# A change to a kernel

A Trainium2 kernel in raw Bass. Each change is traced through the code before it is run; then its result is given, and at the end why.

## The inputs

From the reference program:

~~~python
kernel_name = 'mk_xattn_seq_d2_seqx_r4_0f86f0'
~~~

The reference program's inputs, by name, type and shape:

~~~text
x: float32 [4, 512, 512]
ctx_2048: float32 [4, 64, 512]
mask_BxS2_bf1: bool [4, 64]
mask_BxS2_ik0: int32 [4, 64]
L0_xattn_ln1_w: float32 [512]
L0_xattn_ln1_b: float32 [512]
L0_xattn_q_w: float32 [512, 512]
L0_xattn_q_b: float32 [512]
L0_xattn_k_w: float32 [512, 512]
L0_xattn_k_b: float32 [512]
L0_xattn_v_w: float32 [512, 512]
L0_xattn_v_b: float32 [512]
L0_xattn_cproj_w: float32 [512, 512]
L0_xattn_cproj_b: float32 [512]
L0_xattn_ln2_w: float32 [512]
L0_xattn_ln2_b: float32 [512]
L0_xattn_fc_w: float32 [512, 2048]
L0_xattn_fc_b: float32 [2048]
L0_xattn_proj_w: float32 [2048, 512]
L0_xattn_proj_b: float32 [512]
L1_xattn_q_w: float32 [512, 512]
L1_xattn_q_b: float32 [512]
L1_xattn_kv_w: float32 [512, 1024]
L1_xattn_kv_b: float32 [1024]
L1_xattn_out_w: float32 [512, 512]
L1_xattn_out_b: float32 [512]
L1_xattn_postnorm_w: float32 [512]
L1_xattn_mlp_w1: float32 [512, 2048]
L1_xattn_mlp_b1: float32 [2048]
L1_xattn_mlp_w2: float32 [2048, 512]
L1_xattn_mlp_b2: float32 [512]
~~~

## The kernel

This version passes the check below. Parts that the changes do not touch are left out, as marked.

~~~python
from contextlib import ExitStack
import concourse.bass as bass
from concourse import mybir
F32 = mybir.dt.float32
F32R = mybir.dt.float32r
U8 = mybir.dt.uint8
I32 = mybir.dt.int32
ACT = mybir.ActivationFunctionType
ALU = mybir.AluOpType
AX_X = mybir.AxisListType.X
ds = bass.ds
P = 128
B, S, D = 4, 512, 512
C = 64
H, HD = 16, 32
INNER = 4 * D
KT = D // P
TT = S // P
# ... lines 19 to 24 left out
PRING = 5
NGRP = INNER // D
NCH = D // P
FC1_BANK = (0, 1, 2, 0)
HALF = TT // 2
PAIRS = HG // 2
ONE = 1
class Layer:
    def __init__(self, index, mlp_units, att_units):
        self.index = index
        self.units = att_units
        self.before = mlp_units
# ... lines 37 to 39 left out
NSTEP = len(STEPS)
# ... lines 41 to 48 left out
def fillers(c, last):
    if c < 2:
        names = (f"Q{c + 2}", f"K{c + 2}", f"KC{c + 2}")
    else:
        names = () if last else (f"nQ{c - 2}", f"nK{c - 2}", f"nKC{c - 2}")
    turns = c == 1 and not last
# ... lines 55 to 61 stand in the diff
    for c in range(G):
        turn = [(TURN + 0.5, 1, f"R{c + 1}")] if c + 1 < G else [] if last else [(TURN + 0.5, 1, "nR0")]
# ... lines 64 to 75 stand in the diff
    n = (lambda *us: []) if last else (lambda *us: [f"n{u}" for u in us])
    out = ["Q2", "V"] + p(0) + ["Q3"]
# ... lines 78 to 86 left out
def use0(u, kind=None):
    return FIRST0.index(u) if kind is None else BEGIN0[kind] + UNITS0[kind].index(u)
def since(b, per, n):
# ... lines 90 to 101 stand in the diff
    j, t = STEPS[i % NSTEP]
    return t in (1, 3) or (t == TT and j % 2 == 0)
# ... lines 104 to 109 left out
STACK = 16 * 13
def stack_count(c):
# ... lines 112 to 118 stand in the diff
            return es.enter_context(nc.sbuf_tensor(name, shape, dt))
        started = []
        def sem(name):
            started.append(es.enter_context(nc.semaphore(name)))
            return started[-1]
        bank = [es.enter_context(nc.psum_tensor(f"bank{i}", [P, 512], F32)) for i in range(8)]
        W = sb("W", [P, 4, 2, KT, D], F32R)
        raw = sb("raw", [P, 2, D], F32)
        ident = sb("ident", [P, P], F32)
# ... lines 128 to 141 left out
        FA = sb("FA", [P, max(NF_ATT, NF_MLP)], F32)
        def cut(arena, sizes):
            o, parts = 0, []
# ... lines 145 to 149 left out
        nT = rows_[0:H, 0:2 * P].rearrange("p (s n) -> p s n", s=2)
# ... lines 151 to 156 left out
        xT = xT_.rearrange("p (h k n) -> p h k n", h=2, k=KT)
# ... lines 158 to 164 left out
        tok_, ct_, pf_, sg_, oa_, nm_, qt_, kt_ = cut(FA, [
            TT * D, D, PRING * S, 2 * S, KT * S, 4 * 16, 2 * S, 2 * NK])
        qt = qt_.bitcast(F32R).rearrange("p (h n) -> p h n", h=2)
        kt = kt_.bitcast(F32R).rearrange("p (h n) -> p h n", h=2)
        pf = pf_.rearrange("p (r n) -> p r n", r=PRING)
# ... lines 170 to 175 stand in the diff
        nm_main, nm_ctx, nm = nm_[:, 0:16], nm_[:, 16:32], nm_[:, 32:48]
        xT0_, cT0_, qg_, KB_, VB_, kk_, KM_, first_, PT_, aT_ = cut(RA, [
            2 * KT * S, 2 * KT * P, 2 * 2 * S, 2 * G * HG * C, 2 * G * PAIRS * P, 2 * G * C,
            B * HG * C, P, 2 * PAIRS * 2 * S, 2 * KT * S])
# ... lines 180 to 197 left out
        yT_, g_, *ahead_ = cut(RA, [2 * KT * B * S, 2 * 4 * S] + 3 * [HALF * D])
        yT = yT_.rearrange("p (b h k n) -> p b h k n", b=B, h=2, k=KT)
        gs = g_.rearrange("p (h r n) -> p h r n", h=2, r=4)
        acc_, nt_ = cut(FA, [B * TT * D, TT * D])
        nt_ = nt_.rearrange("p (r t n) -> p r t n", r=2, t=HALF)
        nt, gf = nt_[:, 0, :, :], nt_[:, 1, :, :]
# ... lines 204 to 209 stand in the diff
        par_loaded = sem("par_loaded")
# ... lines 211 to 214 left out
        x_loaded = sem("x_loaded")
        c_loaded = sem("c_loaded")
# ... lines 217 to 219 left out
        pb_full = sem("pb_full")
        pb_free = sem("pb_free")
        act_out = sem("act_out")
# ... lines 223 to 241 left out
        xres_loaded = sem("xres_loaded")
# ... lines 243 to 248 stand in the diff
        w0_loaded = [sem(f"w0_loaded{i}") for i in range(4)]
# ... lines 250 to 267 left out
        acc_added = sem("acc_added")
# ... lines 269 to 283 left out
        def tokens(t):
            return t.rearrange("b (t p) d -> p b t d", p=P)
# ... lines 286 to 321 left out
        def wait_apart(eng, *waits):
            for sem_, v in waits:
                eng.wait_ge(sem_, v)
            eng.sem_inc(passed, 1)
        block = es.enter_context(nc.Block())
        @block.sync
        def _(sp):
            def inputs0(nb):
                sp.dma_start(tok0, tokens(x)[:, ds(nb, 1), :, :]).then_inc(tok_loaded, 16)
# ... lines 331 to 339 left out
            sp.dma_start(mask2, mask_int.rearrange("(o b) c -> o (b c)", o=1)).then_inc(mask_loaded, 16)
# ... lines 341 to 360 left out
            def attention0():
                src, dst = tokens(x), tokens(x1)
                def residual(b, t):
                    sp.dma_start(res0[:, t:t + 1, :], src[:, ds(b, 1), t:t + 1, :]).then_inc(res_loaded, 16)
                def store(b, t):
                    sp.dma_start(dst[:, ds(b, 1), t:t + 1, :], res0[:, t:t + 1, :]).then_inc(stored, 16)
                def batch(b, kind):
                    if kind != REAR:
                        wait_apart(sp, (pb0_full, since(b, USES0, BEGIN0[kind] - 2)))
                        inputs0(b + 1)
                    for t in range(TT):
                        if kind != FRONT:
                            sp.wait_ge(pb0_free, since(b, USES0, use0(f"pO{t}", kind) + 1))
                            store(b - 1, t)
                            wait_apart(sp, (stored, since(b, 64, 16 * (t + 1) - 64)))
                        residual(b, t)
                        if kind == REAR and t == 0:
                            wait_apart(sp, (w0_qo, 2 * KT + ONE))
                            for q in range(4):
                                tokens_ahead(LAYERS[0], q)
                    if kind == REAR:
                        for t in range(TT):
                            sp.wait_ge(pb0_free, since(b, USES0, use0(f"O{t}", kind) + 1))
                            store(b, t)
# ... lines 385 to 387 left out
                with sp.Fori(1, B - 1) as b:
# ... lines 389 to 395 stand in the diff
                def parts(x, nb, c):
                    for half in range(2):
                        wait_apart(sp, (stacked[c % 2][half], at(0, nb, STACK, stack_count(c - 2) if c >= 2 else 0)))
                    sp.dma_start((q_parts, k_parts)[x][c % 2], (qt, kt)[x].bitcast(F32)).then_inc(parted[x][c % 2], 16)
                def stack(nb, c, half, xs=(0, 1)):
                    to = stacked[c % 2][half]
                    heads = slice(2 * half, 2 * half + 2)
                    for x in xs:
                        dst_, src_, order_ = ((QS, q_parts, (0, 0, 1)), (KS, k_parts, (0, 1, 0)))[x]
                        wait_apart(sp, (parted[x][c % 2], at(0, nb, 32, 16 * (c // 2 + 1))))
                        rows_of = src_[c % 2].rearrange("(j p) h n -> p j h n", p=HD)
                        for r, part in enumerate(order_):
                            sp.dma_start(dst_[r * HD:(r + 1) * HD, c % 2, heads, :].bitcast(F32),
                                         rows_of[:, heads, part, :]).then_inc(to, 16)
# ... lines 410 to 413 left out
                def max_row(nb, c):
                    sp.dma_start(QS[ROWMAX:ROWMAX + 1, c % 2, :, :].rearrange("o j (q n) -> o (j q) n", n=P).bitcast(F32),
                                 nT[:, c % 2, :].bitcast(F32)).then_inc(maxed[c % 2], 16)
                def residual(b):
                    sp.dma_start(tok, src[:, ds(b, 1), :, :]).then_inc(xres_loaded, 16)
                def batch(b, last):
# ... lines 420 to 432 left out
                    for c in range(G):
# ... lines 434 to 440 left out
                        if last and c == G - 1:
                            wait_apart(sp, (pb_full, at(0, b, USES, use1(f"R{G - 1}", last) + 1)),
                                       (parted[0][1], at(0, b, 32, 32)), (parted[1][1], at(0, b, 32, 32)))
                            for q in range(2):
                                tokens_ahead(LAYERS[1], q)
# ... lines 446 to 452 stand in the diff
                            parts(0, nb, nc_)
                        sums(HG * c)
                        if ahead:
                            pair(0, (0,))
                            wait_apart(sp, (pb_free, at(0, b, USES, use1(f"{pre}KC{nc_}", last) + 1)))
                            parts(1, nb, nc_)
                        sums(HG * c + 1)
                        if not (last and c == G - 1):
                            u = f"R{c + 1}" if c + 1 < G else "nR0"
                            wait_apart(sp, (pb_free, at(0, b, USES, use1(u, last) + 1)))
# ... lines 463 to 474 left out
                    for t in range(TT):
                        wait_apart(sp, (pb_free, at(0, b, USES, use1(f"O{t}", last) + 1)))
                        sp.dma_start(dst[:, ds(b, 1), t:t + 1, :], tok[:, t:t + 1, :]).then_inc(stored1, 16)
                for b in range(B):
                    sp.wait_ge(layer_stored[b], 16 + ONE)
                sp.dma_start(brow[:, :], w["out_b"].partition_broadcast(P)).then_inc(brow_loaded, 16)
                sp.wait_ge(rows_set, 16 * 8 + ONE)
                for c in range(2):
                    sp.wait_ge(pb_free, use1(f"nQ{c}", first=True) + 1 + ONE)
                    parts(0, 0, c)
# ... lines 485 to 487 left out
                    sp.wait_ge(pb_free, use1(f"nKC{c}", first=True) + 1 + ONE)
# ... lines 489 to 494 stand in the diff
                    batch(b, False)
                batch(B - 1, True)
            def first_inputs1():
# ... lines 498 to 503 stand in the diff
                    for rows_of, n, src in ((QS[ROWMASK:ROWMASK + 1, slot, :, :], S, ones),
                                            (KS[ROWMASK:ROWMASK + 1, slot, :, 0:S], S, zeros),
                                            (KS[ROWMAX:ROWMAX + 1, slot, :, 0:S], S, ones),
                                            (KS[ROWMAX:ROWMAX + 1, slot, :, S:NK], C, ones)):
                        sp.dma_start(rows_of.bitcast(F32), src[:, 0:n].unsqueeze(1).to_broadcast([1, HG, n]))\
                            .then_inc(rows_set, 16)
            def mlp(L):
                if L.index == 0:
# ... lines 512 to 531 left out
                else:
# ... lines 533 to 538 left out
                    onto(1)
                    onto(2)
# ... lines 541 to 549 stand in the diff
                                 acc_[:, b * TT * D:(b + 1) * TT * D].rearrange("p (t d) -> p t d", d=D))\
                        .then_inc(layer_stored[b], 16)
# ... lines 552 to 555 left out
            for b in range(B):
                sp.wait_ge(layer_stored[b], 32 + ONE)
        @block.gpsimd
        def _(pool):
            pool.sem_inc(ident_ready, ONE)
            pool.memset(ident[:], 0.0).then_inc(ident_ready, 1)
# ... lines 562 to 620 left out
            def mlp_group_weights(L, g):
# ... lines 622 to 627 left out
                elif g == 0:
                    pool.wait_ge(pb_full, at(0, B - 1, USES, use1("KC3", True) + 1))
                elif g == 1 and L.index == 0:
                    pool.wait_ge(pb0_full, since(B - 1, USES0, use0("O3", REAR) + 1))
                elif g == 1:
                    pool.wait_ge(pb_full, at(0, B - 1, USES, use1("O3", True) + 1))
                else:
                    pool.wait_ge(a_full, base(L, NGRP * TT) + (g - 1) * B * TT + ONE)
# ... lines 636 to 669 left out
                def batch(b, kind, more=()):
                    if kind != FRONT:
                        residual(b, 1)
                    for c in range(1, G):
                        if c == G - 1 and kind != REAR:
                            spread(b + 1, b)
                        probs(b, c)
                        if kind == FRONT and c == 1:
                            weights_lo(1)
                        for _ in range(2):
                            next(more, None) if more else None
                    if kind != REAR:
                        probs(b + 1, 0)
                    else:
                        residual(b, 0)
# ... lines 685 to 695 left out
            def attention1():
                def batch(b, last):
                    more = mlp_group_weights(LAYERS[1], 0) if last else None
                    for n in range(BSTEP):
                        m, r = C if STEPS[n % NSTEP][1] == TT else P, n % PRING
                        if lo_by_pool(n):
                            wait_apart(pool, (p_exp, at(0, b, BSTEP, n + 1)))
                            pool.tensor_tensor(pl[0:m, r, :], pf[0:m, r, :], ph[0:m, r, :].bitcast(F32),
                                               ALU.subtract).then_inc(p_lo_pool, 1)
                        elif not hi_by_act(n):
                            wait_apart(pool, (p_exp, at(0, b, BSTEP, n + 1)), (pv_step, at(0, b, BSTEP, n - PRING + 1)))
                            pool.tensor_scalar(ph[0:m, r, :], pf[0:m, r, :], 1.0, 0.0,
                                               ALU.mult, ALU.add).then_inc(p_hi, 1)
                        if last and n >= 2 * NSTEP and n % 5 == 0:
                            next(more, None)
                        t, at_t = divmod(n - 3 * NSTEP, TT + 1)
                        if t >= 0 and at_t == 2:
                            wait_apart(pool, (xres_loaded, at(0, b, 16, 16)))
                            pool.tensor_tensor(tok[:, t, :], tok[:, t, :], brow[:, :], ALU.add).then_inc(xres_biased, 1)
                    if last:
                        for _ in more:
                            pass
# ... lines 718 to 733 left out
        def _(act):
# ... lines 735 to 752 left out
            def attention0():
# ... lines 754 to 798 left out
                def p_hi_(b, c):
                    act.wait_ge(o0_full, since(b, G, c - 1))
                    for a in range(PAIRS):
                        act.wait_ge(pt_full, since(b, 2 * G, 2 * c + a + 1))
                        act.activation(PT[:, c % 2, a, 0, :], bank[4 + a][:, :], ACT.Copy).then_inc(pt_hi, 1)
# ... lines 804 to 807 left out
                def batch(b, kind):
                    ahead = kind != REAR
                    if kind != FRONT:
                        o_hi_(b, G - 1, 1)
                    exp(b, 1)
                    q_hi(b, "Q2", kind, b)
                    p_hi_(b, 0)
                    if ahead:
                        sqrt(b + 1)
                        act.activation(cols[:, NPAR + 3:NPAR + 4], cols[:, NPAR:NPAR + 1], ACT.Exp)
                    values(b, kind)
                    q_hi(b, "Q3", kind, b)
                    p_hi_(b, 1)
                    if ahead:
                        context(b, kind)
                    exp(b, 2)
                    if ahead:
                        turned(b + 1, b, 0, kind)
                        turned(b + 1, b, 1, kind)
                        keys_hi(b + 1, b, kind)
                        turned(b + 1, b, 2, kind)
                    p_hi_(b, 2)
                    exp(b, 3)
                    if ahead:
                        turned(b + 1, b, 3, kind)
                    else:
                        sqrt_mlp(LAYERS[0], 0)
                    if kind != FRONT:
                        act.wait_ge(pb0_full, since(b, USES0, use0("pO3", kind) + 1))
                    o_hi_(b, 0)
                    o_hi_(b, 1)
                    if ahead:
                        q_hi(b, "nQ0", kind, b + 1)
                        exp(b + 1, 0)
                    else:
                        turned_mlp(LAYERS[0], 0, 0, 2)
                        turned_mlp(LAYERS[0], 0, 1, 3)
                    p_hi_(b, 3)
                    o_hi_(b, 2)
                    if ahead:
                        q_hi(b, "nQ1", kind, b + 1)
                    else:
                        o_hi_(b, 3)
                        turned_mlp(LAYERS[0], 0, 2, 2)
                        turned_mlp(LAYERS[0], 0, 3, 3)
                def weights_hi(i):
                    act.wait_ge(w0_loaded[i], 16 + ONE)
                    for k in range(KT):
                        act.activation(W[:, (1, 2, 0, 3)[i], 0, k, :], first_w[i][:, k, :], ACT.Copy).then_inc(w0_hi, 1)
# ... lines 857 to 872 left out
                batch(0, FRONT)
# ... lines 874 to 879 stand in the diff
                    act.wait_ge(pb_full, at(0, b, USES, n + 1))
                    return bank[n % 2]
                def hi(b, u, last=False, first=False):
                    kind = u.lstrip("n")
                    if kind[0] in "QK":
                        c = int(kind[-1])
                        own = b + 1 if u[0] == "n" and not first else b
# ... lines 887 to 896 stand in the diff
                        if not first:
# ... lines 898 to 900 left out
                    elif kind[0] == "Q":
                        act.activation(qt[:, 0, :], src[:, :], ACT.Identity, bias=par("q_b1", int(kind[1:])))\
                            .then_inc(act_out, 1)
                        return
                    else:
                        o, n = (S, C) if kind[1] == "C" else (0, S)
                        act.activation(kt[:, 0, o:o + n], src[:, 0:n], ACT.Identity, bias=par("k_b1", int(kind[-1])))\
                            .then_inc(act_out, 1)
                        return
                    act.activation(dst, src, ACT.Copy).then_inc(act_out, 1)
                def batch(b, last):
                    def exp(n):
# ... lines 913 to 927 left out
                        act.activation(pf[0:m, r, :], src, ACT.Exp, scale=SCALE1).then_inc(p_exp, 1)
# ... lines 929 to 933 left out
                    for c in range(G):
                        at_step = {s0 + n: u for s0, n, u in fillers(c, last)}
# ... lines 936 to 947 left out
                    def as_hi_(k):
                        if k == 0:
                            wait_apart(act, (pv_step, at(0, b, BSTEP, BSTEP)))
                        wait_apart(act, (pb_free, at(0, b, USES, use1(f"B{k}", last) + 1)))
# ... lines 952 to 964 left out
                    else:
# ... lines 966 to 971 left out
                        for u in range(2, 4):
# ... lines 973 to 979 stand in the diff
            def mlp(L):
                b1 = col["fc_b" if L.index == 0 else "mlp_b1"]
                def batch(b, g, ahead):
                    def gelu(i):
                        n = base(L, NGRP * NCH) + g * B * NCH + i
# ... lines 985 to 995 stand in the diff
                    gelu(3)
                    if ahead:
                        turned_mlp(L, b + 1, 2)
                        turned_mlp(L, b + 1, 3)
# ... lines 1000 to 1007 stand in the diff
            attention1()
            mlp(LAYERS[1])
        @block.vector
        def _(dve):
# ... lines 1012 to 1036 left out
            def norm_stats(L, nb):
                before = applied(L, 2 * nb - 1) if nb else 4 * B * L.index
                for h in range(2):
                    q = 2 * nb + h
                    dve.wait_ge(nt_loaded[q % 4], 16 * (2 * L.index + q // 4 + 1) + ONE)
# ... lines 1042 to 1075 left out
            def split_lo(dst, src, hi, sem_):
                dve.tensor_tensor(dst, src, hi.bitcast(F32), ALU.subtract).then_inc(sem_, 1)
# ... lines 1078 to 1102 left out
            def attention0():
# ... lines 1104 to 1256 left out
                batch(0, FRONT)
# ... lines 1258 to 1272 stand in the diff
                        t = int(kind[1:])
                        m = C if t == TT else P
                        split_lo(VP[0:m, t, :, HD:2 * HD], src[0:m, :].rearrange("p (h d) -> p h d", h=H),
                                 VP[0:m, t, :, 0:HD], pb_free)
                    elif kind[0] == "Q":
                        dve.scalar_tensor_tensor(out=qt[:, 1, :], in0=src[:, :], scalar=par("q_b1", int(kind[1:])),
                                                 in1=qt[:, 0, :].bitcast(F32), op0=ALU.add,
                                                 op1=ALU.subtract).then_inc(pb_free, 1)
                    else:
                        o, n = (S, C) if kind[1] == "C" else (0, S)
                        dve.scalar_tensor_tensor(out=kt[:, 1, o:o + n], in0=src[:, 0:n], scalar=par("k_b1", int(kind[-1])),
                                                 in1=kt[:, 0, o:o + n].bitcast(F32), op0=ALU.add,
                                                 op1=ALU.subtract).then_inc(pb_free, 1)
# ... lines 1286 to 1298 left out
                def max_turned(b, u, nb, c, last=False, first=False):
                    n = use1(u, last, first)
                    dve.wait_ge(pb_full, at(0, b, USES, n + 1))
                    dve.wait_ge(maxed[c % 2], at(0, nb, 32, 16 * (c // 2)))
                    dve.tensor_copy(nT[:, c % 2, :], bank[n % 2][0:H, 0:P]).then_inc(pb_free, 1)
                def batch(b, last):
# ... lines 1305 to 1318 left out
                    def inverse(q):
# ... lines 1320 to 1322 left out
                        part = s_early[:, q * P:(q + 1) * P]
                        dve.reciprocal(part, part).then_inc(r_ready, 1)
# ... lines 1325 to 1328 left out
                    def scaled(k):
# ... lines 1330 to 1332 left out
                        dve.wait_ge(pb_full, at(0, b, USES, n + 1))
                        dve.tensor_tensor(oa[:, k, :], bank[n % 2][:, :], oa[:, k, :], ALU.mult).then_inc(pb_free, 1)
# ... lines 1335 to 1340 left out
                    for c in range(G):
                        at_step = {s0 + n + 1: u for s0, n, u in fillers(c, last)}
# ... lines 1343 to 1404 left out
                    for t in range(TT):
                        n = use1(f"O{t}", last)
                        dve.wait_ge(pb_full, at(0, b, USES, n + 1))
                        dve.wait_ge(xres_biased, at(0, b, TT, t + 1))
                        dve.tensor_tensor(tok[:, t, :], bank[n % 2][:, :], tok[:, t, :], ALU.add).then_inc(pb_free, 1)
# ... lines 1410 to 1427 left out
            def mlp(L):
                def batch(b, g, ahead):
                    n0_ = base(L, NGRP * NCH) + g * B * NCH
                    def gelu(i):
                        dve.wait_ge(g_act, b * NCH + (n0_ + i + 1 + ONE))
                        if i == 0:
                            dve.wait_ge(a_full, b * NCH + (n0_ + ONE))
                        dve.tensor_copy(gs[:, 0, i, :], gf[:, i % 2, :]).then_inc(g_hi, 1)
                        dve.wait_ge(g_hi, b * NCH + (n0_ + i + 1 + ONE))
                        split_lo(gs[:, 1, i, :], gf[:, i % 2, :], gs[:, 0, i, :], g_lo)
                    def onto_bias(ts):
                        dve.wait_ge(acc_loaded[b], 16 * (L.index + 1) + ONE)
                        dve.wait_ge(brow_loaded, 16 * (2 * L.index + 2) + ONE)
                        for t in ts:
                            a = acc_[:, ds(b * (TT * D) + t * D, D)]
                            dve.tensor_tensor(a, a, brow[:, :], ALU.add).then_inc(biased, 1)
                    gelu(0)
                    if ahead:
                        norm_stats(L, b + 1)
                    gelu(1)
                    if ahead:
                        norm_inverse(L, b + 1)
# ... lines 1450 to 1456 stand in the diff
                        turned_mlp(L, b + 1, 1)
                    gelu(3)
                    if ahead:
                        turned_mlp(L, b + 1, 2)
                        turned_mlp(L, b + 1, 3)
                    if g == 0:
                        onto_bias(range(HALF if b else 0, TT))
                    for t in range(TT):
                        dve.wait_ge(a_full, b * NCH + (n0_ + t + 1 + ONE))
                        if g == 0:
                            dve.wait_ge(biased, at(base(L, TT), b, TT, t + 1))
                        a = acc_[:, ds(b * (TT * D) + t * D, D)]
                        dve.tensor_tensor(a, bank[4 + t][:, :], a, ALU.add).then_inc(acc_added, 1)
# ... lines 1470 to 1477 stand in the diff
            mlp(LAYERS[1])
        @block.tensor
        def _(pe):
# ... lines 1481 to 1493 left out
            def attention0():
# ... lines 1495 to 1641 left out
                pe.transpose(bank[7][:, 0:NPAR], par_rows, ident[0:NPAR, 0:NPAR]).then_inc(par_turned, 1)
# ... lines 1643 to 1655 left out
                batch(0, FRONT)
                pe.wait_ge(w0_qo, 2 * KT + ONE)
# ... lines 1658 to 1663 stand in the diff
                    n = use1(u, last, first)
                    pe.wait_ge(pb_free, at(0, b, USES, n - 1))
                    return bank[n % 2]
                def project(b, u, part, parts, last=False, first=False):
                    kind = u.lstrip("n")
# ... lines 1669 to 1681 stand in the diff
                    else:
                        if first:
# ... lines 1684 to 1690 stand in the diff
                            start, stop = (k, a, d) == (0, 0, 0), (k, a) == (KT - 1, 1)
                            if kind[0] == "V":
                                t = int(kind[1:])
                                m = C if t == TT else P
                                src = cT[:, a, k, :] if t == TT else xT[:, a, k, t * P:(t + 1) * P]
                                op = pe.matmul(dst[0:m, :], src, W[:, 2, d, k, :], start=start, stop=stop)
                            else:
                                c = int(kind[-1])
                                src, m = (cT, C) if kind[:2] == "KC" else (xT, S)
                                op = pe.matmul(dst[:, 0:m], W[:, "QK".index(kind[0]), a, k, c * P:(c + 1) * P],
                                               src[:, d, k, :], start=start, stop=stop)
                    if part == parts - 1:
                        op.then_inc(pb_full, 1)
                def max_step(nb, c, i):
# ... lines 1705 to 1708 left out
                    if t < TT:
                        pe.matmul(bank[2 + i % 2][:, :], QS[0:ROWMAX, c % 2, j, t * P:(t + 1) * P],
                                  KS[0:ROWMAX, c % 2, j, 0:S], start=True, stop=True).then_inc(mm_full, 1)
# ... lines 1712 to 1716 left out
                def max_turn(b, u, nb, c, last=False, first=False):
                    dst = free(b, u, last, first)
                    wait_apart(pe, (nm_ready, at(0, nb, G, c + 1)))
                    pe.transpose(dst[0:H, 0:P], nm, ident[:, :]).then_inc(pb_full, 1)
                def batch(b, last):
# ... lines 1722 to 1744 left out
                    def output(t, ks):
# ... lines 1746 to 1753 left out
                        if KT - 1 in ks:
                            op.then_inc(pb_full, 1)
                    def spread_inverse(k):
# ... lines 1757 to 1761 left out
                        else:
                            for q in range(TT):
                                op = pe.matmul(dst[:, q * P:(q + 1) * P], pick_last[:, q * P:(q + 1) * P], s_last,
# ... lines 1765 to 1771 stand in the diff
                            scores(NSTEP * c + i)
# ... lines 1773 to 1777 left out
                            if i in at_step:
                                u, part, n = at_step[i]
                                project(b, u, part, n, last)
# ... lines 1781 to 1810 left out
                    output(0, range(KT - 1, KT))
# ... lines 1812 to 1819 stand in the diff
                            max_step(0, 0, i)
                        project(0, f"nV{t}", part, 2, first=True)
# ... lines 1822 to 1824 left out
                with pe.Fori(0, B - 1) as b:
                    batch(b, False)
                batch(B - 1, True)
            def mlp(L):
                def batch(b, g, ahead):
# ... lines 1830 to 1843 left out
                    def fc2(i):
                        if i == 0:
                            wait_apart(pe, (acc_added, b * NCH + (n + ONE)))
                        pe.wait_ge(g_lo, b * NCH + (n + i + 1 + ONE))
                        for t in range(TT):
                            for a, d in HL:
                                op = pe.matmul(bank[4 + t][:, :], gs[:, a, i, t * P:(t + 1) * P],
                                               W[:, slot + 1, d, i, :],
                                               start=(i == 0 and a == 0 and d == 0),
# ... lines 1853 to 1866 stand in the diff
                    fc1(3)
# ... lines 1868 to 1876 left out
                if L.index == 0:
                    pe.wait_ge(pb0_free, since(B - 1, USES0, use0("O3", REAR) + 1))
                else:
                    pe.wait_ge(pb_free, at(0, B - 1, USES, use1("O3", True) + 1))
                for b in range(B):
# ... lines 1882 to 1889 stand in the diff
            mlp(LAYERS[1])
_WEIGHTS = {
# ... lines 1892 to 1900 left out
def kernel(**inputs):
# ... lines 1902 to 1906 left out
    def dram_in(name):
# ... lines 1908 to 1911 left out
        return nc.dram_tensor(f"in_{name}_dram", a.shape, mybir.dt.from_np(a.dtype), kind="ExternalInput").ap()
    main = [dram_in(n) for n in ("x", "ctx_2048", "mask_BxS2_bf1", "mask_BxS2_ik0")]
    weights = {k: dram_in(v) for k, v in _WEIGHTS.items()}
# ... lines 1915 to 1920 stand in the diff
~~~

## The check

Each version is built for the chip and then run in the instruction-level simulator with its race detector on. The run must end, and the outputs must be finite and agree with the reference within bounds. A version can fail by a data race, a semaphore race, a deadlock, NaN or inf, wrong values, a read of memory that it has not written, or a refusal by the build. The simulator fills memory that was never written with NaN and refuses most reads of bytes that still belong to an earlier tile. The race detector takes semaphore waits and drains, with what follows from them, as order. Queue order serves between TensorE's matmuls and transposes, except in the row-tile case below; on another engine it does not order a compute instruction's write after an earlier compute instruction's read, whatever the distance. It also counts as data races, when nothing orders them, two engines on one PSUM bank and 32-partition quadrant, reads included; two matmuls from different row tiles of one tiling mode into one bank and quadrant; and two Pool instructions in which different Q7 cores both read or both write the same 16 partitions, the cores being counted from each operand's start partition. A wait on an engine's compute instruction covers its earlier compute instructions. Most reads of SBUF or PSUM bytes last written under another tensor's name are refused, padding included.

## Change 1, to the kernel above

~~~diff
--- before.py
+++ after.py
@@ -55,7 +55,7 @@
     spans = ((1, 5), (6, 5), (11, 1)) if turns else ((1, 6), (7, 5), (12, 1))
     plan = [(s0, n, u) for (s0, n), u in zip(spans, names)]
     if turns:
-        plan += [(s0, 1, f"nT{k}") for k, s0 in enumerate((12, 13, 15, 18))] + [(19, 1, "nC")]
+        plan += [(s0, 1, f"nT{k}") for k, s0 in enumerate((12, 13, 14, 15))] + [(16, 1, "nC")]
     return plan
 def results(last):
     out = []
@@ -64,12 +64,14 @@
         out += [u for _, _, u in sorted(fillers(c, last) + turn)]
     out += [f"B{k}" for k in range(KT)] if last else ["nV0", "nV1", "B0", "nV2", "B1", "nV3", "B2", "nV4", "B3"]
     return out + [f"O{t}" for t in range(TT)]
-FIRST = ([f"nT{k}" for k in range(KT)] + ["nC", "nQ0", "nK0", "nKC0", "nQ1", "nK1", "nKC1"]
+FIRST = (["nC", "nQ0", "nK0", "nKC0", "nQ1", "nK1", "nKC1"]
          + [f"nV{t}" for t in range(TT)] + ["nR0", f"nV{TT}"])
 def first_max(t, part):
     at = 2 * t + part
     return range((5 * at + 1) // 2, (5 * (at + 1) + 1) // 2)
-BODIES1 = {False: results(False), True: results(True)}
+ORDERS1 = {False: results(False), True: results(True)}
+BODIES1 = {last: [u for u in us if u[:2] != "nT"] for last, us in ORDERS1.items()}
+FIRST_X = {"nKC0": (0, 1), "nK1": (2, 3)}
 FIRST0 = ["C", "T0", "K0", "T1", "K1", "T2", "T3", "Q0", "Q1"]
 def results0(first, last):
     p = (lambda *ts: []) if first else (lambda *ts: [f"pO{t}" for t in ts])
@@ -90,12 +92,12 @@
     return b * per + ((max(n, 0) if isinstance(b, int) and b == 0 else n) + ONE)
 def split_by_act(names):
     return [u for u in names if u.lstrip("n")[0] not in "RBO"]
-USES, SPLITS = len(BODIES1[False]), len(split_by_act(BODIES1[False]))
+USES, SPLITS = len(BODIES1[False]), len(split_by_act(ORDERS1[False]))
 def use1(u, last=False, first=False):
     return FIRST.index(u) if first else len(FIRST) + BODIES1[last].index(u)
 def split1(u, last=False, first=False):
     return split_by_act(FIRST).index(u) if first else \
-        len(split_by_act(FIRST)) + split_by_act(BODIES1[last]).index(u)
+        len(split_by_act(FIRST)) + split_by_act(ORDERS1[last]).index(u)
 def hi_by_act(i):
     return True
 def lo_by_pool(i):
@@ -112,7 +114,7 @@
     return 16 * 7 if c < 2 else STACK
 def at(base, b, per, n):
     return b * per + (base + max(n, 0) + ONE)
-def program(nc, x, ctx, mask_bool, mask_int, w, x1, xm, x2, q_parts, k_parts, out):
+def program(nc, x, ctx, mask_bool, mask_int, w, x1, xm, x2, q_parts, k_parts, x_turned, out):
     es = ExitStack()
     with es:
         def sb(name, shape, dt):
@@ -170,6 +172,7 @@
         sg = sg_.rearrange("p (r n) -> p r n", r=2)
         oa = oa_.rearrange("p (k n) -> p k n", k=KT)
         tok = tok_.rearrange("p (t n) -> p t n", t=TT)
+        tokT = tok_.rearrange("p (k n) -> p k n", k=KT)
         ctok = ct_[0:C, :]
         s_early = ct_[C:C + EARLY, :]
         s_last = ct_[3 * HD:3 * HD + HG * TT, 0:P]
@@ -204,6 +207,7 @@
         ahead_ = [t.bitcast(F32).rearrange("p (t n) -> p t n", t=HALF) for t in ahead_]
         late = pf_[:, 0:2 * HALF * D].rearrange("p (r t n) -> p r t n", r=2, t=HALF)
         raws = [[nt, gf] + [ahead_[(q - 1) % 3] for q in range(2, 2 * B)] for _ in LAYERS]
+        x_stage = {nb: [nt_[:, 0, k % 2, :] if nb < B - 1 else pf[:, k, :] for k in range(KT)] for nb in range(1, B)}
         raws[1][2:4] = [late[:, 0, :, :], late[:, 1, :, :]]
         halves = [nt, gf] + (2 * B - 2) * [nt]
         ident_ready = sem("ident_ready")
@@ -243,6 +247,11 @@
         xres_biased = sem("xres_biased")
         stored1 = sem("stored1")
         rows_set = sem("rows_set")
+        x_full = sem("x_full")
+        x_hi = sem("x_hi")
+        x_moved = sem("x_moved")
+        x_stored = [sem(f"x_stored{i}") for i in range(2)]
+        x_split = sem("x_split")
         stored = sem("stored")
         layer_stored = [sem(f"layer_stored{b}") for b in range(B)]
         raw_loaded = [es.enter_context(nc.semaphore(f"raw_loaded{i}")) for i in range(2)]
@@ -389,7 +398,8 @@
                     batch(b, BODY)
                 batch(B - 1, REAR)
             def inputs1(nb):
-                sp.dma_start(tok, tokens(xm)[:, ds(nb, 1), :, :]).then_inc(x_loaded, 16)
+                if not (isinstance(nb, int) and nb == 0):
+                    sp.dma_start(tokT, x_turned[ds(nb, 1), :, :, :].rearrange("o p k n -> p (o k) n")).then_inc(x_loaded, 16)
                 sp.dma_start(ctok, ctx[ds(nb, 1), :, :].rearrange("o c d -> (o c) d")).then_inc(c_loaded, 16)
             def attention1():
                 src, dst = tokens(xm), tokens(x2)
@@ -446,7 +456,7 @@
                         if c:
                             sums(HG * c - 1)
                         if c == 2 and not last:
-                            wait_apart(sp, (pb_full, at(0, b, USES, use1(f"nT{KT - 1}") + 1)))
+                            wait_apart(sp, (x_split, at(0, b, KT, KT)))
                             residual(b)
                         if ahead:
                             wait_apart(sp, (pb_free, at(0, b, USES, use1(f"{pre}Q{nc_}", last) + 1)))
@@ -489,6 +499,11 @@
                     parts(1, 0, c)
                     for half in range(2):
                         stack(0, c, half, (1,) if c == 0 else (0, 1))
+                    if c == 0:
+                        for k in range(KT):
+                            x_store(B - 1, k)
+                for i in range(2):
+                    sp.wait_ge(x_stored[i], 16 * (B - 1) * KT // 2 + ONE)
                 sp.wait_ge(pb_free, use1("nR0", first=True) + 1 + ONE)
                 max_row(0, 0)
                 with sp.Fori(0, B - 1) as b:
@@ -498,6 +513,9 @@
                 for b in range(2):
                     sp.wait_ge(layer_stored[b], 16 + ONE)
                 inputs1(0)
+            def x_store(nb, k):
+                sp.wait_ge(x_moved, KT * nb + k + 1 + ONE)
+                sp.dma_start(x_turned[nb, :, k, :], x_stage[nb][k]).then_inc(x_stored[k % 2], 16)
             def constant_rows1():
                 sp.wait_ge(f_full, NGRP * NCH * B + ONE)
                 for slot in range(2):
@@ -541,9 +559,11 @@
                     sp.wait_ge(normed, applied(L, 4) + ONE)
                     tokens_ahead(L, 7)
                 for b in range(B):
-                    if b == 2 and L.index == 0:
+                    if b >= 2 and L.index == 0:
+                        for k in range(KT):
+                            x_store(b - 1, k)
+                    if b == B - 1 and L.index == 0:
                         first_inputs1()
-                    if b == B - 1 and L.index == 0:
                         constant_rows1()
                     sp.wait_ge(acc_added, NGRP * TT * B * (L.index + 1) - (B - 1 - b) * TT + ONE)
                     sp.dma_start(dst[:, b, :, :],
@@ -874,6 +894,19 @@
                 with act.Fori(1, B - 1) as b:
                     batch(b, BODY)
                 batch(B - 1, REAR)
+            def x_out(nb, k):
+                act.wait_ge(x_full, KT * nb + k + 1 + ONE)
+                src = bank[3 if nb < B - 1 else 2 + k % 2][:, :]
+                if nb == 0:
+                    act.activation(xT[:, 0, k, :], src, ACT.Copy).then_inc(x_hi, 1)
+                else:
+                    v = KT * (nb - 1) + k
+                    if nb < B - 1 and v > 1:
+                        act.wait_ge(x_stored[k % 2], 16 * (v // 2) + ONE)
+                    elif nb == B - 1 and k == 0:
+                        act.wait_ge(layer_stored[1], 16 + ONE)
+                        act.wait_ge(layer_stored[2], 16 + ONE)
+                    act.activation(x_stage[nb][k], src, ACT.Copy).then_inc(x_moved, 1)
             def attention1():
                 def full(b, u, last, first):
                     n = use1(u, last, first)
@@ -887,10 +920,14 @@
                         if not (first and c == 0):
                             wait_apart(act, (parted["QK".index(kind[0])][(c + 1) % 2],
                                              at(0, own, 32, 16 * ((c - 1) // 2 + 1) if c else 0)))
+                    if kind[0] == "T":
+                        k = int(kind[1:])
+                        if k == 0:
+                            wait_apart(act, (x_loaded, at(0, b, 16, 16)))
+                        act.activation(xT[:, 0, k, :], tokT[:, k, :], ACT.Copy).then_inc(act_out, 1)
+                        return
                     src = full(b, u, last, first)
-                    if kind[0] == "T":
-                        dst, src = xT[:, 0, int(kind[1:]), :], src[:, :]
-                    elif kind == "C":
+                    if kind == "C":
                         dst, src = cT[:, 0, :, :], src[:, 0:KT * C].rearrange("p (k n) -> p k n", k=KT)
                     elif kind[0] == "V":
                         t = int(kind[1:])
@@ -973,7 +1010,11 @@
                             turned_mlp(LAYERS[1], 0, u, 2 + u % 2)
                 act.activation(cols[:, NPAR + 3:NPAR + 4], cols[:, NPAR:NPAR + 1], ACT.Exp)
                 for u in split_by_act(FIRST):
+                    for k in FIRST_X.get(u, ()):
+                        x_out(B - 1, k)
                     hi(0, u, first=True)
+                for i in range(2):
+                    act.wait_ge(x_stored[i], 16 * (B - 1) * KT // 2 + ONE)
                 with act.Fori(0, B - 1) as b:
                     batch(b, False)
                 batch(B - 1, True)
@@ -985,11 +1026,18 @@
                         wait_apart(act, (f_full, b * NCH + (n + 1 + ONE)), (g_lo, b * NCH + (n - min(i, 1) + ONE)))
                         act.activation(gf[:, i % 2, :], bank[FC1_BANK[i]][:, :], ACT.Gelu_apprx_tanh,
                                        bias=cols[:, b1 + g * NCH + i:b1 + g * NCH + i + 1]).then_inc(g_act, 1)
+                    leaving = L.index == 0 and g == NGRP - 1 and b > 0
                     gelu(0)
                     gelu(1)
                     if ahead:
                         sqrt_mlp(L, b + 1)
+                    if leaving:
+                        x_out(b - 1, 0)
+                        x_out(b - 1, 1)
                     gelu(2)
+                    if leaving:
+                        x_out(b - 1, 2)
+                        x_out(b - 1, 3)
                     if ahead:
                         turned_mlp(L, b + 1, 0)
                         turned_mlp(L, b + 1, 1)
@@ -1000,8 +1048,12 @@
                 for b in range(B):
                     batch(b, 0, b < B - 1)
                 for g in range(1, NGRP):
-                    with act.Fori(0, B) as b:
-                        batch(b, g, False)
+                    if L.index == 0 and g == NGRP - 1:
+                        for b in range(B):
+                            batch(b, g, False)
+                    else:
+                        with act.Fori(0, B) as b:
+                            batch(b, g, False)
             act.wait_ge(consts, 2 + ONE)
             attention0()
             mlp(LAYERS[0])
@@ -1258,15 +1310,19 @@
                 with dve.Fori(1, B - 1) as b:
                     batch(b, BODY)
                 batch(B - 1, REAR)
+            def x_lo(k):
+                dve.wait_ge(x_hi, k + 1 + ONE)
+                split_lo(xT[:, 1, k, :], bank[3][:, :], xT[:, 0, k, :], x_moved)
             def attention1():
                 def lo(b, u, last=False, first=False):
                     kind = u.lstrip("n")
                     dve.wait_ge(act_out, at(0, b, SPLITS, split1(u, last, first) + 1))
-                    src = bank[use1(u, last, first) % 2]
                     if kind[0] == "T":
                         k = int(kind[1:])
-                        split_lo(xT[:, 1, k, :], src[:, :], xT[:, 0, k, :], pb_free)
-                    elif kind == "C":
+                        split_lo(xT[:, 1, k, :], tokT[:, k, :], xT[:, 0, k, :], x_split)
+                        return
+                    src = bank[use1(u, last, first) % 2]
+                    if kind == "C":
                         split_lo(cT[:, 1, :, :], src[:, 0:KT * C].rearrange("p (k n) -> p k n", k=KT),
                                  cT[:, 0, :, :], pb_free)
                     elif kind[0] == "V":
@@ -1450,7 +1506,14 @@
                         norm_apply(L, 2 * b + 2)
                     if g == 0 and b:
                         onto_bias(range(HALF))
+                    leaving = L.index == 0 and g == NGRP - 1 and b == 1
+                    if leaving:
+                        x_lo(0)
+                        x_lo(1)
                     gelu(2)
+                    if leaving:
+                        x_lo(2)
+                        x_lo(3)
                     if ahead:
                         turned_mlp(L, b + 1, 0)
                         norm_apply(L, 2 * b + 3)
@@ -1470,8 +1533,12 @@
                 for b in range(B):
                     batch(b, 0, b < B - 1)
                 for g in range(1, NGRP):
-                    with dve.Fori(0, B) as b:
-                        batch(b, g, False)
+                    if L.index == 0 and g == NGRP - 1:
+                        for b in range(B):
+                            batch(b, g, False)
+                    else:
+                        with dve.Fori(0, B) as b:
+                            batch(b, g, False)
             attention0()
             mlp(LAYERS[0])
             attention1()
@@ -1658,6 +1725,15 @@
                 with pe.Fori(1, B - 1) as b:
                     batch(b, BODY)
                 batch(B - 1, REAR)
+            def x_turn(nb, k):
+                if k == 0:
+                    pe.wait_ge(acc_added, (NGRP - 1) * B * TT + (nb + 1) * TT + ONE)
+                pe.wait_ge(x_moved, KT * nb + k - (nb == B - 1 and k > 0) + ONE)
+                for t in range(TT):
+                    at_t = nb * TT * D + t * D + k * P
+                    op = pe.transpose(bank[3 if nb < B - 1 else 2 + k % 2][:, t * P:(t + 1) * P],
+                                      acc_[:, at_t:at_t + P], ident[:, :])
+                op.then_inc(x_full, 1)
             def attention1():
                 U = LAYERS[1].before
                 def free(b, u, last, first):
@@ -1669,13 +1745,7 @@
                     nb = b if first else b + 1
                     n = use1(u, last, first)
                     dst = free(b, u, last, first) if part == 0 else bank[n % 2]
-                    if kind[0] == "T":
-                        k = int(kind[1:])
-                        if k == 0:
-                            wait_apart(pe, (x_loaded, at(0, nb, 16, 16)))
-                        for t in range(TT):
-                            op = pe.transpose(dst[:, t * P:(t + 1) * P], tok[:, t, k * P:(k + 1) * P], ident[:, :])
-                    elif kind == "C":
+                    if kind == "C":
                         wait_apart(pe, (c_loaded, at(0, nb, 16, 16)))
                         for k in range(KT):
                             op = pe.transpose(dst[:, k * C:(k + 1) * C], ctok[:, k * P:(k + 1) * P], ident[0:C, 0:C])
@@ -1684,7 +1754,7 @@
                             pe.wait_ge(pb_free, use1("nC", first=True) + 1 + ONE)
                             pe.wait_ge(w_lo, U + {"Q": KT, "K": 3 * KT, "V": 5 * KT}[kind[0]] + ONE)
                         elif kind == "Q0":
-                            wait_apart(pe, (pb_free, at(0, b, USES, use1("nC", last) + 1)))
+                            wait_apart(pe, (pb_free, at(0, b, USES, use1("nC", last) + 1)), (x_split, at(0, b, KT, KT)))
                         mine = [(k, a, d) for k in range(KT) for a, d in HL]
                         mine = mine[len(mine) * part // parts:len(mine) * (part + 1) // parts]
                         for k, a, d in mine:
@@ -1765,7 +1835,8 @@
                                                start=True, stop=True)
                         op.then_inc(pb_full, 1)
                     for c in range(G):
-                        at_step = {s0 + part: (u, part, n) for s0, n, u in fillers(c, last) for part in range(n)}
+                        at_step = {s0 + part: (u, part, n) for s0, n, u in fillers(c, last) for part in range(n)
+                                   if u[:2] != "nT"}
                         ahead = not (last and c == G - 1)
                         nb, nc_ = (b, c + 1) if c + 1 < G else (b + 1, 0)
                         for i in range(NSTEP):
@@ -1812,8 +1883,11 @@
                     for t in range(1, TT):
                         output(t, range(KT))
                 for u in FIRST[:FIRST.index("nV0")]:
+                    for k in FIRST_X.get(u, ()):
+                        x_turn(B - 1, k)
                     project(0, u, 0, 1, first=True)
                 pe.wait_ge(consts, 5 + ONE)
+                pe.wait_ge(x_moved, KT * B + ONE)
                 for t in range(TT):
                     for part in range(2):
                         for i in first_max(t, part):
@@ -1853,14 +1927,23 @@
                                                stop=(i == NCH - 1 and a == 1))
                             if i == NCH - 1:
                                 op.then_inc(a_full, 1)
+                    leaving = L.index == 0 and g == NGRP - 1 and b > 0
                     fc1(0)
                     fc1(1)
+                    if leaving:
+                        x_turn(b - 1, 0)
                     fc2(0)
+                    if leaving:
+                        x_turn(b - 1, 1)
                     fc1(2)
+                    if leaving:
+                        x_turn(b - 1, 2)
                     if ahead:
                         evacuated(L, b + 1, 0)
                         turn_mlp(L, b + 1, 0)
                     fc2(1)
+                    if leaving:
+                        x_turn(b - 1, 3)
                     if ahead:
                         evacuated(L, b + 1, 1)
                         turn_mlp(L, b + 1, 1)
@@ -1882,8 +1965,12 @@
                     batch(b, 0, b < B - 1)
                 for g in range(1, NGRP):
                     pe.wait_ge(w_lo, L.before + L.units + (g + 1) * 2 * KT + ONE)
-                    with pe.Fori(0, B) as b:
-                        batch(b, g, False)
+                    if L.index == 0 and g == NGRP - 1:
+                        for b in range(B):
+                            batch(b, g, False)
+                    else:
+                        with pe.Fori(0, B) as b:
+                            batch(b, g, False)
             attention0()
             mlp(LAYERS[0])
             attention1()
@@ -1915,6 +2002,7 @@
     between = [nc.dram_tensor(n, (B, S, D), F32, kind="Internal").ap() for n in ("after_att0", "after_layer0", "after_att1")]
     out = nc.dram_tensor("out_0_dram", (B, S, D), F32, kind="ExternalOutput").ap()
     parts = [nc.dram_tensor(n, (2, P, 2, m), F32, kind="Internal").ap() for n, m in (("q_parts", S), ("k_parts", NK))]
-    program(nc, *main, weights, *between, *parts, out)
+    x_turned = nc.dram_tensor("x_turned", (B, P, KT, S), F32, kind="Internal").ap()
+    program(nc, *main, weights, *between, *parts, x_turned, out)
     r = run_bass_kernel_spmd(nc, [arrays], core_ids=[0])
     return r.results[0]["out_0_dram"]
~~~

### Trace

1. The diff, in order.
 - `fillers`: nT spans move to steps 12 to 15, nC to 16.
 - `FIRST` loses nT; `ORDERS1` keeps nT while `BODIES1` drops it; `FIRST_X` is added.
 - `USES` counts without nT; `SPLITS` and `split1` count with it.
 - `program` takes the DRAM tensor `x_turned`; `tokT` is a view of `tok_`; `x_stage` points into `nt_` (nb 1, 2) or `pf` (nb 3).
 - Semaphores x_full, x_hi, x_moved, x_stored[2], x_split.
 - SP: `inputs1` loads tokT for nb>0; `residual` waits x_split; `x_store` runs in the mlp tail and in attention1; `first_inputs1` moves to b == 3.
 - ACT: `x_out`; "T" in `hi` reads tokT; leaving calls; last mlp group unrolled.
 - DVE: `x_lo`; "T" in `lo` reads tokT and increments x_split; leaving calls; unrolled group.
 - PE: `x_turn`; nT removed from `project`; Q0 waits x_split; leaving calls; unrolled group.
 - `kernel` allocates x_turned (4,128,4,512).

2. Counts. nT no longer takes a PSUM turn, so pb_full and pb_free use `BODIES1`. ACT still increments act_out for nT, and `SPLITS` uses `ORDERS1`. DVE increments x_split four times per batch; `at(0, b, KT, KT)` gives 4b+4+ONE, which matches. x_loaded no longer has the nb=0 load; in batch b=0 the wait is 16+ONE, the load of nb=1. This agrees.

3. Does residual(b) overwrite tok while tokT is still read? DVE's last split waits act_out, so x_split covers both ACT's and DVE's reads; SP waits for all four. Closed by `wait_apart(sp, (x_split, at(0, b, KT, KT)))`. Removing the PE's x_loaded wait is covered by the ACT one at k == 0, as ACT is the first reader and DVE follows it.

4. DRAM x_turned: row 0 is never written, and `inputs1` skips it. Rows 1 and 2 are stored in the mlp tail and row 3 in attention1. Before the batch loop SP waits each x_stored at 16*3*4//2 = 96+ONE. Each semaphore gets six stores (v = 0,2,4,6 and two of row 3 for slot 0), 6*16 = 96. All rows have landed before they are loaded.

5. Past the initial `ONE`, x_moved has two incrementers: DVE for nb=0 (1 to 4), ACT afterwards. `x_turn(1, 0)` waits 4+ONE before x_full reaches 5, so ACT's first increment follows DVE's fourth. No ambiguous wait.

6. PSUM. For nb 0 to 2 bank 3 alone is used; FC1 uses 0, 1, 2 and fc2 4 to 7. `x_turn(nb,k)` waits 4nb+k on x_moved, so the former content has been taken. For nb=3, k=1 waits 12 (bank 3 drained), k=2 waits 13 (bank 2 drained), k=3 waits 14. `max_step` on banks 2 and 3 comes after `x_moved >= 16+ONE`. The mlp's bank 2 before nb=3: g_act and g_lo precede acc_added of the last batch, which k == 0 awaits. This side holds.

7. FA layout in elements. Attention: tok 0..2048, ct 2048..2560, pf 2560..5120, sg 5120..6144, oa 6144..8192, nm 8192..8256, qt 8256..9280, kt 9280 onward. MLP: acc 0..8192, nt_ 8192..10240, with r=0 at 8192..9216 and gf at 9216..10240. The body of `cut` is left out; the running offset `o` and part sizes give this consecutive layout.

8. Is the ctok load (2048..2560) safe against `x_turn(1, k)` reading acc batch 1? It is issued at b == 3, after `x_store(1, k)` waited x_moved for nb=1, and after layer_stored[1]. Closed. Are the pf stages (2560..4608) for nb=3 safe against acc batches 1 and 2? ACT waits layer_stored[1] and [2] at k == 0, and x_full covers PE's reads. Closed too.

9. x_stage for nb 1 and 2 lies at 8192..8704 (even k) and 8704..9216 (odd k). Reuse: nb=1 gives v = 0..3, nb=2 gives v = 4..7. ACT at v=2 waits 16, v=4 waits 32, v=6 waits 48 on x_stored[0]: that covers stores v=0, 2, 4. The stores of v=6 and v=7 have no later user of the stage by that name, hence no wait in x_out; for nb=3 the stage is pf.

10. Question: who writes 8192..9216 next? qt occupies 8256..9280. In `for u in split_by_act(FIRST)` the order is nC, nQ0, ... . At nQ0 ACT runs `act.activation(qt[:, 0, :], src[:, :], ...)`, writing 8256..8768. That overlaps slot 0 (v=6's source) and the start of slot 1 (v=7's). DVE then writes qt[:, 1, :], 8768..9280, on slot 1.

11. What orders those writes after the DMA reads of `x_store(2, 2)` and `x_store(2, 3)`?
 - ACT's own waits at nQ0: the parted wait is skipped by `not (first and c == 0)`; `full` waits pb_full only.
 - FIRST_X has no entry for nC or nQ0; x_out(3, 0) comes before nKC0, after nQ0, and it waits layer_stored, not x_stored.
 - PE for nQ0 waits pb_free of nC and w_lo; for nC it waits c_loaded. The ctok DMA is issued by SP after the two stores, but SP does not wait on x_stored in between. The Trainium skill's DMA page says that completion is not FIFO per issuing engine and that only the completion semaphore orders DMAs, so c_loaded says nothing about the earlier stores.
 - layer_stored[2] and [3] are other DMAs as well.
 - Waits on x_stored exist only in the new lines: x_out at values up to 48, SP before max_row, and ACT after the whole FIRST loop. The latter two come later than ACT's nQ0 write; SP's final wait even follows parts(0, 0, 0), which reads qt.
So the reads of v=6 and v=7 and the write of qt are unordered.

12. Could the order arise through x_moved? It records ACT's copy into the stage, before the DMA starts. SP waits on it to issue; nothing returns. The overlap therefore remains open on every schedule as far as a detector of semaphore order is concerned, even if the DMA usually ends in time.

13. The remaining places: x_turned store shapes are [128,512] to [128,512]; the ACT and DVE operands are legal PSUM reads and SBUF writes. Where xT lies against the MLP arenas is in omitted lines, so that point stays undecided. No cyclic wait appears: x_store(2) waits on work of batch 3 that does not need SP's later issues.

14. Forecast: no hang or value fault comes earlier. The first thing to be reported should be the unordered pair of the stage-slot DMA reads and ACT's (then DVE's) write of qt in the same bytes of FA, a data race.

Verdict before the run: it fails with a data race (chance of passing: 7 in 100).

### Result

The version passed the check. It also gave the right result on a Trainium2 chip.

## Why change 1 passed

A near version failed with a data race:

~~~text
RaceCondition: Single-core race (core 0)
WRITE(FA) without proper synchronization with prior op READ(FA) which is PE instruction #2634, but this WRITE is only synchronized with PE instructions through #2609. The current op is SDMA packets on HWDGE queue of SP (qSPDynamicHW) engines 0,1,2,3,4,5,6,7,8,9,10,11,12,13,14,15 (#79 on engine 0).
Prior Instruction I-9952 :  PE Matmult wait:S[x_moved]>=5 out=[dt.float32@bank3_set:[[512, 128], [1, 128]]] in=[dt.float32@ident_set:[[128, 128], [1, 128]], dt.float32@FA_set+2048:[[10432, 128], [1, 128]]] start_tensor_calc=True stop_tensor_calc=True is_transpose=True tile_size=(128, 128) tile_position=(0, 0) 
[cut]
~~~

From that version to this one:

~~~diff
--- before.py
+++ after.py
@@ -560,10 +560,9 @@
                     tokens_ahead(L, 7)
                 for b in range(B):
-                    if b == 2 and L.index == 0:
-                        first_inputs1()
                     if b >= 2 and L.index == 0:
                         for k in range(KT):
                             x_store(b - 1, k)
                     if b == B - 1 and L.index == 0:
+                        first_inputs1()
                         constant_rows1()
                     sp.wait_ge(acc_added, NGRP * TT * B * (L.index + 1) - (B - 1 - b) * TT + ONE)
~~~

The easiest place to break is the `ctok` load, which writes FA 2048 to 2560, the bytes where the MLP keeps batch 1 of `acc_`. `x_turn(1, k)` reads them. At `b == 3` the SP first runs `x_store(2, k)`, whose `sp.wait_ge(x_moved, KT * nb + k + 1 + ONE)` reaches 13. ACT moves only after `x_full`, so PE's reads for nb 1 and 2 are over before `first_inputs1()`.

The near version called it at `b == 2`, ahead of `x_store(1, k)`, behind only `layer_stored[0]` and `[1]`. Its message names a PE read at `FA_set+2048` with `S[x_moved]>=5`, which is `x_turn(1, 0)`, t = 0, and an SP DMA write, most likely `ctok`.

The other risk is ACT's `qt` write at 8256 over stages still being read by `x_store(2, 2)` and `(2, 3)`. The rule, from the DMA skill page: within one queue of one SDMA engine, a completed later descriptor guarantees that earlier ones have finished reading. Stores (128 partitions) and `ctok` (64) each use all 16 engines of SP's queue. PE's nC waits `c_loaded`, and ACT waits for nC before nQ0. That the detector credits this is likely; no message shows it.

The trace in hindsight. Step 11 went wrong: "c_loaded says nothing about the earlier stores". It took "not FIFO" from the DMA page and left out the other half: on one engine's queue a later completion does guarantee that earlier reads are done. The hazard was a write after a read, so that half decided it. What remained was to count engines: `x_store` has 128 partitions and `ctok` has C = 64, so both spread over 16, and `inputs1(0)` is issued after the stores on the same SP queue. Then `wait_apart(pe, (c_loaded, ...))` in nC, ACT's `full` for nC and ACT's own order lead to the `qt` write.

Step 12's "nothing returns" is false for the same reason, and step 14 fell with them. Step 8 was sound: it named the `ctok` overlap and the x_moved wait that closes it, the very fault of the near version.

To carry over. When a buffer that a DMA reads is reused, check whether a later DMA on the same queue, covering the same SDMA engines, has been waited for in full: by the skill page that orders the earlier reads. When a load is moved earlier, list every engine still reading its destination bytes.
